# A change to a kernel

A Trainium2 kernel in raw Bass. Each change is traced through the code before it is run; then its result is given, and at the end why.

## The inputs

The reference program's inputs, by name, type and shape:

~~~text
x: float32 [64, 128, 128]
adj: int32 [64, 128, 128]
L0_gnn_Wq: float32 [128, 128]
L0_gnn_bq: float32 [128]
L0_gnn_Wk: float32 [128, 128]
L0_gnn_bk: float32 [128]
L0_gnn_Wv: float32 [128, 128]
L0_gnn_bv: float32 [128]
L0_gnn_Wo: float32 [128, 128]
L0_gnn_bo: float32 [128]
L0_ffn_gamma: float32 [128]
L0_ffn_beta: float32 [128]
L0_ffn_Wr: float32 [128, 8]
L0_ffn_br: float32 [8]
L0_ffn_W1: float32 [8, 128, 256]
L0_ffn_b1: float32 [8, 256]
L0_ffn_W2: float32 [8, 256, 128]
L0_ffn_b2: float32 [8, 128]
~~~

## The kernel

This version passes the check below. Parts that the changes do not touch are left out, as marked.

~~~python
from contextlib import ExitStack
import concourse.bass as bass
from concourse import mybir
F32 = mybir.dt.float32
BF16 = mybir.dt.bfloat16
I32 = mybir.dt.int32
U32 = mybir.dt.uint32
ALU = mybir.AluOpType
ACT = mybir.ActivationFunctionType
AX = mybir.AxisListType.X
MASKED = -1.0e30
EMPTY_ROW = -5.0e29
# ... lines 13 to 16 left out
BLOCKS = 2
TILE = 128 * BLOCKS
SLOT = 32
QUAD = 4
TURN = 8
def wait_from_one(engine, semaphore, value):
    if isinstance(value, int) and value <= 0:
        return
    engine.wait_ge(semaphore, value)
def build(nc, x, adj, Wq, bq, Wk, bk, Wv, bv, Wo, bo, gamma, beta, Wr, br, W1, b1, W2, b2, out):
    G, N, D = x.shape
    E, _, HID = W1.shape
# ... lines 29 to 31 left out
    TURNS = G // TURN
    QUADS = G // QUAD
    TOKENS = G * N
    ROW = D + 2
    REGION = TOKENS + TILE
    TILES = (2 * TOKENS + E * (TILE - 1)) // TILE
    SPARE = BLOCKS * (TILES - 2 * TOKENS // TILE)
    PADS = BLOCKS * E + SPARE
# ... lines 40 to 42 left out
    table = nc.dram_tensor("table", [E * REGION + SPARE * 128, ROW], F32, kind="Internal").ap()
    results = nc.dram_tensor("results", [2 * TOKENS + PADS * 128, D], F32, kind="Internal").ap()
    assert N == 128 and D == 128 and W2.shape[2] == D and G % TURN == 0 and E == 8
    with ExitStack() as ctx:
        def sb(name, shape, dt=F32):
            return ctx.enter_context(nc.sbuf_tensor(name, shape, dt))
# ... lines 49 to 84 left out
        adj_raw = sb("adj_raw", [128, 2, QUAD, N], I32)
# ... lines 86 to 107 left out
        top_i = sb("top_i", [128, QUAD, E], U32)
        top_f = sb("top_f", [128, QUAD, 2])
        gap = sb("gap", [128, QUAD])
        exp_gap = sb("exp_gap", [128, G])
        gates = sb("gates", [128, 2, G])
        pick = sb("pick", [128, 2, QUAD, E])
        picked = sb("picked", [128, QUAD, E], BF16)
        before = sb("before", [128, 128], BF16)
        all_ones = sb("all_ones", [128, 128], BF16)
        base = sb("base", [128, E])
        place = sb("place", [128, QUAD, E])
        placed = sb("placed", [128, 2, QUAD, E])
# ... lines 120 to 127 stand in the diff
        tiles_of = sb("tiles_of", [128, E])
        tiles_upto = sb("tiles_upto", [128, E])
        skip = sb("skip", [128, E])
        tile_no = sb("tile_no", [128, TILES])
        tile_e = sb("tile_e", [128, TILES])
        tile_row = sb("tile_row", [128, TILES])
        tile_tmp = sb("tile_tmp", [128, 2, TILES])
        tile_e_i = sb("tile_e_i", [128, TILES], I32)
        tile_row_i = sb("tile_row_i", [128, TILES], I32)
        ew = sb("ew", [128, E, EW])
        tw = sb("tw", [128, RING, EW])
        t_row = sb("t_row", [128, RING, BLOCKS, ROW])
        t_xnT = sb("t_xnT", [D, RING, TILE])
        t_hid = sb("t_hid", [128, RING, CH, TILE])
        t_y = sb("t_y", [128, RING, BLOCKS, D])
        to_f = sb("to_f", [128, RING, BLOCKS])
        to_i = sb("to_i", [128, RING, BLOCKS], U32)
        both = sb("both", [128, RING, QUAD, 2 * D])
        P = ctx.enter_context(nc.psum_tensor("P", [128, 8, 512], F32))
        P_SCORES, P_T, P_PREP, P_CTX = 0, 4, 6, 7
# ... lines 148 to 152 left out
        s_x = [sem(f"s_x_loaded_{t}") for t in range(TURNS)]
        s_ones = sem("s_ones")
        s_ident0 = sem("s_ident_zeroed")
        s_const = sem("s_constants")
# ... lines 157 to 178 left out
        s_v = sem("s_v_slots")
# ... lines 180 to 207 left out
        s_xn = sem("s_xnT")
        s_lg = sem("s_logits_product")
        s_logit = sem("s_logits")
# ... lines 211 to 215 left out
        s_pl = sem("s_place_chain")
# ... lines 217 to 219 left out
        s_pad_set = sem("s_pad_rows_preset")
        s_spare = sem("s_spare_rows_stored")
        s_pad = sem("s_pad_places")
        s_pad_scat = sem("s_pads_scattered")
# ... lines 224 to 246 left out
        def missing(t, c):
            return isinstance(t, int) and not 0 <= 2 * t + c < QUADS
        def upto(t, c, each=1, more=0):
            return t * (2 * each) + (c * each + more)
        def laps(t, c, each=1, more=0):
            return t * each + (c // 2 * each + more)
        def quad_of(t, c):
            return bass.ds(t * TURN + c * QUAD, QUAD)
# ... lines 255 to 257 left out
        def no_tile(lap, b):
            return isinstance(lap, int) and not 0 <= RING * lap + b < TILES
# ... lines 260 to 268 left out
        def _(sp):
            x_t = x.rearrange("(t g) n d -> t n g d", g=TURN)
            sp.dma_start(X[:, 0:TURN, :], x_t[0]).then_inc(s_x[0], 16)
            sp.dma_start(adj_raw[:, 0], adj_q[0]).then_inc(s_adj[0], 16)
            sp.dma_start(adj_raw[:, 1], adj_q[1]).then_inc(s_adj[1], 16)
            for dst, src in ((wq[:, :], Wq), (wk[:, :], Wk), (wv[:, :], Wv), (wo[:, :], Wo),
                             (bq_col[:, :], col(bq)), (bk_col[:, :], col(bk)), (bv_col[:, :], col(bv)),
                             (bo_row[:, :], row(bo)), (br_row[:, :], row(br))):
                sp.dma_start(dst, src).then_inc(s_w1, 16)
            for t in range(1, TURNS):
                sp.dma_start(X[:, t * TURN:(t + 1) * TURN, :], x_t[t]).then_inc(s_x[t], 16)
            for dst, src in ((gamma_col[:, :], col(gamma)), (beta_col[:, :], col(beta)), (wr[:, :], Wr),
                             (ew[:, :, 0:HID], W1.rearrange("e d h -> d e h")),
                             (ew[:, :, EW_B2:EW_B2 + D], b2.unsqueeze(0).to_broadcast([128, E, D]))):
                sp.dma_start(dst, src).then_inc(s_w2, 16)
            for c in range(CH):
                sp.dma_start(ew[:, :, EW_W2 + c * D:EW_W2 + (c + 1) * D],
                             W2[:, c * 128:(c + 1) * 128, :].rearrange("e p d -> p e d")).then_inc(s_w2, 16)
                sp.dma_start(ew[:, :, EW_B1 + c:EW_B1 + c + 1], b1[:, c * 128:(c + 1) * 128].rearrange("e (p a) -> p e a", a=1),
                             allow_slow_non_contiguous=True).then_inc(s_w2, 16)
            sp.wait_ge(s_pad_set, 3)
            sp.dma_start(table[E * REGION:E * REGION + SPARE * 128, :].rearrange("(i p) c -> p i c", p=128),
                         pad_row[:, BLOCKS * E:PADS, :]).then_inc(s_spare, 16)
            def spread_k(turn, j):
                sp.wait_ge(s_kd_zero, 2)
                sp.wait_ge(s_k, turn * 2 + j + 1)
                for h in range(HEADS):
                    rows = slice(h * HD, (h + 1) * HD)
                    sp.dma_start(k_diag[rows, j, :, h, :], kT[rows, :].rearrange("p (k n) -> p k n", k=QUAD)).then_inc(s_kd[j], 16)
            sp.wait_ge(s_kd_zero, 2)
            spread_k(0, 0)
            def turn_sp(t, last):
                for j in range(2):
                    if not (last and j == 1):
                        spread_k(t + (j + 1) // 2, (j + 1) % 2)
                    if not last:
                        sp.wait_ge(s_kd_zero, 2)
                        sp.wait_ge(s_mask, t * 2 + j + 1)
                        sp.dma_start(adj_raw[:, j], adj_q[t * 2 + (j + 2)]).then_inc(s_adj[j], 16)
            turn_sp(0, False)
# ... lines 309 to 318 stand in the diff
                                      max_val=E * REGION + SPARE * 128 - TILE)
                wait_from_one(sp, s_tT, lap * RING + (b - RING + 1))
                wait_from_one(sp, s_to, lap * RING + (b - RING + 1))
                sp.dma_start(t_row[:, b], table[bass.ds(first, TILE), :].rearrange("(a p) c -> p a c", p=128)).then_inc(s_load[b], 16)
            tile_slots(sp, load_tile, 0)
            for b in range(RING):
                sp.wait_ge(s_ys[b], 16 * BLOCKS * len(range(b, TILES, RING)))
            pairs = results[0:2 * TOKENS, :].rearrange("(q k n i) d -> q n k (i d)", k=QUAD, n=N, i=2)
            def load_both(lap, b):
                sp.wait_ge(s_spare, 16)
                wait_from_one(sp, s_add, lap * (RING * 2 * QUAD) + (b - RING + 1) * 2 * QUAD)
                sp.dma_start(both[:, b], pairs[lap * RING + b]).then_inc(s_both[b], 16)
            for b in range(RING):
                load_both(0, b)
            with sp.Fori(1, QUADS // RING) as lap:
# ... lines 334 to 336 left out
        def _(pool):
            nc.gpsimd.memset(ident[:, :], 0.0).then_inc(s_ident0, 1)
            nc.gpsimd.memset(identb[:, :], 0.0).then_inc(s_ident0, 1)
            pool.wait_ge(s_ident0, 2)
            for m in (ident, identb):
                nc.gpsimd.affine_select(out=m[:, :], in_=m[:, :], compare_op=ALU.not_equal, fill=1.0, base=0,
                                        pattern=[[-1, 128]], channel_multiplier=1).then_inc(s_const, 1)
            nc.gpsimd.iota(iota_e[:, :], pattern=[[1, E]], base=0, channel_multiplier=0,
                           allow_small_or_imprecise_dtypes=True).then_inc(s_const, 1)
            all_rows = pad_row[:, :, :].rearrange("p i c -> p (i c)")
            nc.gpsimd.memset(all_rows, 0.0).then_inc(s_pad_set, 1)
            nc.gpsimd.memset(all_ones[:, :], 1.0).then_inc(s_const, 1)
# ... lines 349 to 362 stand in the diff
            nc.gpsimd.iota(pad_row[:, :, D], pattern=[[128, PADS]], base=2 * TOKENS - 1, channel_multiplier=1,
                           allow_small_or_imprecise_dtypes=True).then_inc(s_pad_set, 1)
            nc.gpsimd.memset(pad_row[:, :, D + 1], -1.0).then_inc(s_pad_set, 1)
            def normalise(t, j):
                quad = bass.ds(t * TURN + QUAD * j, QUAD)
                wide = [128, QUAD, D]
                pool.wait_ge(s_rstd, 1)
                wait_from_one(pool, s_xhatT, t * 2 + j)
                nc.gpsimd.tensor_tensor(xhat[:, :, :], X[:, quad, :], mean[:, quad].unsqueeze(2).to_broadcast(wide),
                                        ALU.subtract).then_inc(s_centred, 1)
                pool.wait_ge(s_rstd, 1)
                pool.wait_ge(s_centred, t * 2 + j + 1)
                nc.gpsimd.tensor_tensor(xhat[:, :, :], xhat[:, :, :], rstd[:, quad].unsqueeze(2).to_broadcast(wide),
                                        ALU.mult).then_inc(s_xhat, 1)
                pool.wait_ge(s_ab, 1)
                nc.gpsimd.tensor_tensor(X[:, quad, :], X[:, quad, :], attn_bias[:, :].unsqueeze(1).to_broadcast(wide),
                                        ALU.add).then_inc(s_xc, 1)
            def normalise2(t, c):
# ... lines 381 to 387 stand in the diff
                pool.wait_ge(s_zm, upto(t, c, 1, 1))
                wait_from_one(pool, s_scat[r], laps(t, c, 16 * 2 * QUAD))
                nc.gpsimd.tensor_tensor(token_row[:, r, :, 0:D], z_mid[:, :, :], rstd2[:, r, :].unsqueeze(2).to_broadcast(wide),
                                        ALU.mult).then_inc(s_z, 1)
            def scatter(t, c):
                if missing(t, c):
                    return
# ... lines 395 to 401 stand in the diff
                        nc.gpsimd.indirect_dma_start(
                            out=table, out_offset=bass.IndirectOffsetOnAxis(ap=place_i[:, r, i, k:k + 1], axis=0),
                            in_=token_row[:, r, k, :], in_offset=None).then_inc(s_scat[r], 16)
            normalise(0, 0)
            normalise(0, 1)
            def turn_pool(t, last):
# ... lines 408 to 431 stand in the diff
                                                 in_=t_y[:, b, a, :], in_offset=None).then_inc(s_ys[b], 16)
            for b in range(RING):
                scatter_tile(1, b)
            with pool.Fori(2, FULL_LAPS + 1) as laps_done:
                for b in range(RING):
                    scatter_tile(laps_done, b)
            for b in range(TILES % RING):
                scatter_tile(FULL_LAPS + 1, b)
        @block.tensor
        def _(pe):
            mm = nc.tensor.matmul
            pe.wait_ge(s_w1, 16 * n_attn_weights)
            pe.wait_ge(s_bvw, 1)
            pe.wait_ge(s_ones, 1)
            pe.wait_ge(s_const, 3)
            mm(P[:, P_CTX, 0:D], bv_wide[:, :], wo[:, :], start=True, stop=False)
            mm(P[:, P_CTX, 0:D], ones_row[:, :], bo_row[:, :], start=False, stop=True)
            mm(P[:, P_CTX, R_LOGIT:R_RANK].rearrange("p (k e) -> p k e", e=E), ones_row[:, :],
               br_row[:, :].unsqueeze(1).to_broadcast([1, QUAD, E]), start=True, stop=True).then_inc(s_ab_mm, 1)
# ... lines 451 to 457 stand in the diff
            def prep_q(t, j):
                pe.wait_ge(s_xT, t * 2 + j + 1)
                mm(P[:, P_PREP, :], wq[:, :], xT[:, :], start=True, stop=True).then_inc(s_qmm, 1)
            def prep_k(t, j):
                pe.wait_ge(s_q, t * 2 + j + 1)
                mm(P[:, P_PREP, :], wk[:, :], xT[:, :], start=True, stop=True).then_inc(s_kmm, 1)
            def prep_v(t, j):
                pe.wait_ge(s_k, t * 2 + j + 1)
# ... lines 466 to 468 left out
            def scores(t, n, half):
# ... lines 470 to 477 left out
                bias = mask_bias[:, j, k, :].unsqueeze(1).to_broadcast([128, HALF, N])
# ... lines 479 to 483 left out
                pe.wait_ge(s_exp, t * TURN + n + 1)
                for half in range(2):
                    wait_from_one(pe, s_pTe, (t * TURN + n) * 2 + (half - 1))
                    for h in range(HALF):
                        last = nc.tensor.transpose(P[:, P_T + half, h * N:(h + 1) * N], probs[:, n % 2, half * HALF + h, :], ident[:, :])
                    last.then_inc(s_pT, 1)
            def context(t, n):
                pe.wait_ge(s_pTe, (t * TURN + n) * 2 + 2)
# ... lines 492 to 505 stand in the diff
                              v_slots[:, n // QUAD, n % QUAD, h, :], probsT[:, h, :], start=True, stop=True,
                              tile_position=(0, slot * SLOT))
                last.then_inc(s_pv, 1)
            def context_back(g):
                pe.wait_ge(s_cr, g + 1)
                for group in range(2):
                    last = nc.tensor.transpose(P[:, P_CTX, group * 128:(group + 1) * 128], ctxT_raw[:, group * N:(group + 1) * N], ident[:, :])
                last.then_inc(s_back, 1)
            def context_turn(g):
                pe.wait_ge(s_norm, g + 1)
                nc.tensor.transpose(P[:, P_CTX, 0:N], ctxn[:, :, :].rearrange("p h d -> p (h d)"), ident[:, :]).then_inc(s_cT, 1)
            def project(g):
                pe.wait_ge(s_cTe, g + 1)
                mm(P[:, P_CTX, 0:D], ctxT[:, :], wo[:, :], start=True, stop=True).then_inc(s_wo, 1)
            def z_transposed(t, c):
# ... lines 521 to 527 stand in the diff
                last.then_inc(s_zT, 1)
            def logits(t, c):
                if missing(t, c):
                    return
                pe.wait_ge(s_w2, 16 * n_expert_weights)
                pe.wait_ge(s_br, 1)
                pe.wait_ge(s_xn, upto(t, c, 1, 1))
                wait_from_one(pe, s_pl, upto(t, c, 4, -2))
                for k in range(QUAD):
                    last = mm(P[:, P_CTX, R_LOGIT + k * E:R_LOGIT + (k + 1) * E], xnT[:, k * N:(k + 1) * N], wr[:, :],
                              start=True, stop=True)
                last.then_inc(s_lg, 1)
# ... lines 540 to 546 stand in the diff
                mm(P[:, P_CTX, R_RANK:R_TOTAL], before[:, :], flat, start=True, stop=False, skip_group_check=True)
                for k in range(1, QUAD):
                    mm(P[:, P_CTX, R_RANK + k * E:R_TOTAL], all_ones[:, :], flat[:, 0:(QUAD - k) * E], start=False,
                       stop=(k == QUAD - 1), skip_group_check=True)
                for k in range(QUAD):
                    last = mm(P[:, P_CTX, R_TOTAL:R_TOTAL + E], all_ones[:, :], flat[:, k * E:(k + 1) * E], start=(k == 0),
                              stop=(k == QUAD - 1), skip_group_check=True)
                last.then_inc(s_rank, 1)
            def turn_pe(t, first, last):
                for n in range(TURN):
                    prev = not (first and n == 0)
                    more = not (last and n + 2 >= TURN)
                    turn_probs(t, n)
                    if prev:
                        context_back(t * TURN + (n - 1))
# ... lines 562 to 568 stand in the diff
                        scores(t, n + 2, 1)
                    if prev:
                        project(t * TURN + (n - 1))
                    j, k = n // QUAD, n % QUAD
                    one, two = (t + (j + 1) // 2, (j + 1) % 2), (t + 1, j)
                    if k == 0 and not (last and j == 1):
                        prep_k(*one)
                    if k == 1 and not (last and j == 1):
                        prep_v(*one)
# ... lines 578 to 587 left out
            prep_q(0, 1)
            for n in range(2):
                for half in range(2):
                    scores(0, n, half)
            turn_pe(0, True, False)
            turn_pe(1, False, False)
            with pe.Fori(2, TURNS - 1) as t:
                turn_pe(t, False, False)
            turn_pe(TURNS - 1, False, True)
# ... lines 597 to 606 stand in the diff
                pe.wait_ge(s_load[b], lap * 16 + 16)
                wait_from_one(pe, s_txn, lap * RING + (b - 1))
                for a in range(BLOCKS):
                    last = nc.tensor.transpose(P[:, P_TT + b % 2, a * 128:(a + 1) * 128], t_row[:, b, a, 0:D], ident[:, :])
                last.then_inc(s_tT, 1)
            def tile_hidden(lap, b):
                pe.wait_ge(s_txn, lap * RING + (b + 1))
                pe.wait_ge(s_tw, lap * RING + (b + 1))
                wait_from_one(pe, s_tg, lap * RING + (b - 1))
                for c in range(CH):
                    mm(P[:, P_TH + b % 2 * CH + c, 0:TILE], tw[:, b, c * 128:(c + 1) * 128], t_xnT[:, b, :],
                       start=True, stop=True).then_inc(s_th, 1)
            def tile_result(lap, b):
# ... lines 620 to 622 left out
                for a in range(BLOCKS):
# ... lines 624 to 634 left out
        def _(act):
# ... lines 636 to 646 left out
            def prep_k(t, j):
                act.wait_ge(s_kmm, t * 2 + j + 1)
                if not (isinstance(t, int) and t == 0 and j == 0):
# ... lines 650 to 666 left out
            def log_std(t, c):
                if missing(t, c):
                    return
                act.wait_ge(s_var2, upto(t, c, 1, 1))
                fn(ln_var[:, :], var2[:, :], ACT.Ln).then_inc(s_lnv, 1)
                act.wait_ge(s_lnv, upto(t, c, 1, 1))
                fn(guess[:, :], ln_var[:, :], ACT.Exp, scale=-0.5).then_inc(s_guess, 1)
            def exp_of_gap(t, c):
                if missing(t, c):
                    return
                act.wait_ge(s_gap, upto(t, c, 1, 1))
                fn(exp_gap[:, quad_of(t, c)], gap[:, :], ACT.Exp).then_inc(s_eg, 1)
            def xn_out(t, c):
                if missing(t, c):
                    return
                act.wait_ge(s_w2, 16 * n_expert_weights)
                act.wait_ge(s_zT, upto(t, c, 1, 1))
                wait_from_one(act, s_lg, upto(t, c))
# ... lines 685 to 690 stand in the diff
                    if not (last and n + 1 >= TURN):
                        exps(t + (n + 1) // TURN, (n + 1) % TURN)
                    j, k = n // QUAD, n % QUAD
# ... lines 694 to 703 stand in the diff
                        prep_q(t + 1, j)
                    raw_out(t, n)
            nc.scalar.preload_act_table_set("natural_log_exp_and_others")
            prep_xT(0, 0)
            prep_q(0, 0)
            prep_k(0, 0)
            prep_xT(0, 1)
            prep_q(0, 1)
            exps(0, 0)
            turn_act(0, True, False)
            turn_act(1, False, False)
            with act.Fori(2, TURNS - 1) as t:
# ... lines 716 to 725 stand in the diff
                fn(t_xnT[:, b, :], P[:, P_TT + b % 2, 0:TILE], ACT.Identity, bias=beta_col[:, 0:1],
                   scale=gamma_col[:, 0:1]).then_inc(s_txn, 1)
            def tile_gelu(lap, b):
                wait_from_one(act, s_ty, lap * RING + (b - RING + 1))
                for c in range(CH):
                    act.wait_ge(s_th, lap * (RING * CH) + (b * CH + c + 1))
                    last = fn(t_hid[:, b, c, :], P[:, P_TH + b % 2 * CH + c, 0:TILE], ACT.Gelu,
                              bias=tw[:, b, EW_B1 + c:EW_B1 + c + 1])
                last.then_inc(s_tg, 1)
# ... lines 735 to 740 left out
            def store(q):
                act.wait_ge(s_w2, 16 * n_expert_weights)
                act.wait_ge(s_add, q * (2 * QUAD) + 2 * QUAD)
                act.dma_start(out_q[q], X[:, bass.ds(q * QUAD, QUAD), :]).then_inc(s_out, 16)
            with act.Fori(0, QUADS) as q:
                store(q)
            act.wait_ge(s_out, 16 * QUADS)
        @block.vector
        def _(dve):
# ... lines 750 to 760 left out
            def mean_and_m2():
# ... lines 762 to 765 left out
                then(v.tensor_tensor(mean[:, :], me, mo, ALU.add))
                then(v.tensor_scalar(mean[:, :], mean[:, :], 0.5, None, ALU.mult))
                then(v.tensor_tensor(tmp_a[:, :], stats[:, :, 2], stats[:, :, 5], ALU.add))
                then(v.scalar_tensor_tensor(out=tmp_a[:, :], in0=tmp_a[:, :], scalar=1.0 / D, in1=tmp_b[:, :],
                                            op0=ALU.mult, op1=ALU.add))
            for t in range(TURNS):
                dve.wait_ge(s_x[t], 16)
                for g in range(t * TURN, (t + 1) * TURN):
                    last = v.bn_stats(stats[:, g, :], X[:, g, :])
            last.then_inc(s_stat, 1)
            dve.wait_ge(s_stat, 1)
            mean_and_m2()
            v.tensor_scalar(tmp_a[:, :], tmp_a[:, :], EPS, None, ALU.add).then_inc(s_var, 1)
            dve.wait_ge(s_w1, 16 * n_attn_weights)
            v.tensor_copy(bv_wide[:, :], bv_col[:, 0:1].to_broadcast([128, 128])).then_inc(s_bvw, 1)
            dve.wait_ge(s_std, 1)
            v.reciprocal(rstd[:, :], tmp_b[:, :]).then_inc(s_rstd, 1)
# ... lines 783 to 789 stand in the diff
                wait_from_one(dve, s_sc, t * 16 + (8 * j - 8))
                v.tensor_scalar(mask_bias[:, j], adj_raw[:, j], 0.0, MASKED, ALU.is_equal, ALU.mult).then_inc(s_mask, 1)
            def v_out(t, j):
                dve.wait_ge(s_vmm, t * 2 + j + 1)
                wait_from_one(dve, s_pv, t * TURN + (QUAD * j - QUAD))
                v.tensor_copy(v_slots[:, j, :, :, 0:HD].rearrange("p k h d -> p (k h) d"),
                              P[:, P_PREP, :].rearrange("p (a d) -> p a d", d=HD)).then_inc(s_v, 1)
            def score_banks(n):
                first = P_SCORES + 2 * (n % 2)
                return P[:, first:first + 2, :].rearrange("p b (h m) -> p (b h) m", h=HALF)
# ... lines 800 to 804 left out
            def less_max(t, n):
                dve.wait_ge(s_max, t * TURN + n + 1)
                wait_from_one(dve, s_pT, (t * TURN + n) * 2 - 2)
                m = row_max[:, n, :].unsqueeze(2).to_broadcast([128, HEADS, N])
                v.tensor_tensor(probs[:, n % 2], score_banks(n), m, ALU.subtract).then_inc(s_sub, 1)
            def normalise(g):
# ... lines 811 to 814 left out
                v.tensor_tensor(ctxn[:, :, :], back[:, :, 0:HD], rden[:, :].unsqueeze(2).to_broadcast([128, HEADS, HD]),
                                ALU.mult).then_inc(s_norm, 1)
            def residual(t, n):
# ... lines 818 to 820 left out
                xg = X[:, bass.ds(g, 1), :].rearrange("p a d -> p (a d)")
                v.tensor_tensor(xg, P[:, P_CTX, 0:D], xg, ALU.add).then_inc(s_res, 1)
# ... lines 823 to 825 left out
            def flag_rows(t):
                dve.wait_ge(s_max, t * TURN + TURN)
                v.tensor_scalar(no_edge[:, bass.ds(t * TURN, TURN)], row_max[:, :, 0], EMPTY_ROW, HUGE, ALU.is_le,
                                ALU.mult).then_inc(s_edge, 1)
            def variance(t, c):
                if missing(t, c):
# ... lines 832 to 836 left out
                v.tensor_tensor(m2_sum[:, :], stats2[:, r, :, 2], stats2[:, r, :, 5], ALU.add).then_inc(s_ln2, 1)
                v.tensor_tensor(mean_sum[:, :], me, mo, ALU.add).then_inc(s_ln2, 1)
# ... lines 839 to 844 left out
                v.scalar_tensor_tensor(out=m2_sum[:, :], in0=m2_sum[:, :], scalar=1.0 / D, in1=mean_gap[:, :],
                                       op0=ALU.mult, op1=ALU.add).then_inc(s_ln2, 1)
                dve.wait_ge(s_ln2, upto(t, c, 7, 5))
                v.tensor_scalar(var2[:, :], m2_sum[:, :], 1.0 + EPS, EPS * EPS, ALU.mult, ALU.add).then_inc(s_var2, 1)
            def refine(t, c):
                if missing(t, c):
                    return
                dve.wait_ge(s_guess, upto(t, c, 1, 1))
                dve.wait_ge(s_var2, upto(t, c, 1, 1))
                v.tensor_tensor(newton[:, :], guess[:, :], guess[:, :], ALU.mult).then_inc(s_ln2, 1)
                dve.wait_ge(s_ln2, upto(t, c, 7, 6))
                v.scalar_tensor_tensor(out=newton[:, :], in0=newton[:, :], scalar=-0.5, in1=var2[:, :],
                                       op0=ALU.mult, op1=ALU.mult).then_inc(s_ln2, 1)
                dve.wait_ge(s_ln2, upto(t, c, 7, 7))
                v.scalar_tensor_tensor(out=rstd2[:, c % 2, :], in0=newton[:, :], scalar=1.5, in1=guess[:, :],
                                       op0=ALU.add, op1=ALU.mult).then_inc(s_rstd2, 1)
            def route(t, c):
                if missing(t, c):
                    return
                r = c % 2
                dve.wait_ge(s_lg, upto(t, c, 1, 1))
                v.tensor_tensor(logit[:, :, :], P[:, P_CTX, R_LOGIT:R_RANK].rearrange("p (k e) -> p k e", e=E),
                                br_wide[:, :, :], ALU.add).then_inc(s_logit, 1)
                dve.wait_ge(s_br, 1)
                dve.wait_ge(s_logit, upto(t, c, 1, 1))
                for k in range(QUAD):
                    last = v.max(top[:, k, :], logit[:, k, :])
                last.then_inc(s_rt, 1)
                dve.wait_ge(s_rt, upto(t, c, 4, 1))
                wait_from_one(dve, s_eg, upto(t, c))
                v.tensor_tensor(gap[:, :], top[:, :, 1], top[:, :, 0], ALU.subtract).then_inc(s_gap, 1)
                for k in range(QUAD):
                    last = v.max_index(top_i[:, k, :], top[:, k, :], logit[:, k, :])
                last.then_inc(s_rt, 1)
                dve.wait_ge(s_rt, upto(t, c, 4, 2))
                v.tensor_copy(top_f[:, :, :], top_i[:, :, 0:2]).then_inc(s_rt, 1)
                dve.wait_ge(s_rt, upto(t, c, 4, 3))
                for i in range(2):
                    last = v.tensor_tensor(pick[:, i], iota_e[:, :].unsqueeze(1).to_broadcast([128, QUAD, E]),
                                           top_f[:, :, i].unsqueeze(2).to_broadcast([128, QUAD, E]), ALU.is_equal)
                last.then_inc(s_rt, 1)
                v.tensor_copy(token_row[:, r, :, D + 1], top_f[:, :, 0])
                dve.wait_ge(s_rt, upto(t, c, 4, 4))
                wait_from_one(dve, s_rank, upto(t, c))
                v.tensor_tensor(picked[:, :, :], pick[:, 0], pick[:, 1], ALU.add).then_inc(s_pick, 1)
            def places(t, c):
                if missing(t, c):
                    return
                dve.wait_ge(s_rank, upto(t, c, 1, 1))
                v.tensor_tensor(place[:, :, :], P[:, P_CTX, R_RANK:R_TOTAL].rearrange("p (k e) -> p k e", e=E),
                                base[:, :].unsqueeze(1).to_broadcast([128, QUAD, E]), ALU.add).then_inc(s_pl, 1)
                dve.wait_ge(s_pl, upto(t, c, 4, 1))
                v.tensor_tensor(base[:, :], P[:, P_CTX, R_TOTAL:R_TOTAL + E], base[:, :], ALU.add).then_inc(s_pl, 1)
                dve.wait_ge(s_pl, upto(t, c, 4, 2))
                v.tensor_tensor(placed[:, :, :, :], pick[:, :, :, :], place[:, :, :].unsqueeze(1).to_broadcast([128, 2, QUAD, E]),
                                ALU.mult).then_inc(s_pl, 1)
                dve.wait_ge(s_pl, upto(t, c, 4, 3))
                v.reduce_sum(place_f[:, :, :], placed[:, :, :, :], AX).then_inc(s_pl, 1)
                dve.wait_ge(s_pl, upto(t, c, 4, 4))
                v.tensor_copy(place_i[:, c % 2], place_f[:, :, :]).then_inc(s_place, 1)
            def turn_dve(t, first, last):
                for n in range(TURN):
                    if n == TURN - 1:
                        flag_rows(t)
                    prev = not (first and n == 0)
                    more = not (last and n + 1 >= TURN)
                    nxt = (t + (n + 1) // TURN, (n + 1) % TURN)
                    j, k = n // QUAD, n % QUAD
                    if more:
                        maxima(*nxt)
                    if prev:
# ... lines 916 to 921 stand in the diff
                        residual(*((t, n - 1) if n else (t - 1, TURN - 1)))
                    if k == 1 and not (last and j == 1):
# ... lines 924 to 934 stand in the diff
            maxima(0, 0)
            less_max(0, 0)
            turn_dve(0, True, False)
            turn_dve(1, False, False)
            with dve.Fori(2, TURNS - 1) as t:
                turn_dve(t, False, False)
# ... lines 941 to 959 stand in the diff
            next_table(v.tensor_copy(tiles_of[:, :], tiles_i[:, :]))
            v.tensor_scalar(skip[:, :], tiles_of[:, :], -float(TILE), float(REGION), ALU.mult, ALU.add)
            next_table(v.tensor_copy(tiles_upto[:, 0:1], tiles_of[:, 0:1]))
            for e in range(1, E):
                next_table(v.tensor_tensor(tiles_upto[:, e:e + 1], tiles_upto[:, e - 1:e], tiles_of[:, e:e + 1], ALU.add))
            v.tensor_scalar(tile_row[:, :], tile_no[:, :], float(TILE), None, ALU.mult)
            next_table(v.tensor_scalar(tile_e[:, :], tile_no[:, :], tiles_upto[:, 0:1], None, ALU.is_ge))
            for e in range(E):
                if e:
                    v.scalar_tensor_tensor(out=tile_e[:, :], in0=tile_no[:, :], scalar=tiles_upto[:, e:e + 1],
                                           in1=tile_e[:, :], op0=ALU.is_ge, op1=ALU.add)
                next_table(v.tensor_scalar(tile_tmp[:, e % 2, :], tile_no[:, :], tiles_upto[:, e:e + 1], skip[:, e:e + 1],
                                           ALU.is_ge, ALU.mult))
                next_table(v.tensor_tensor(tile_row[:, :], tile_row[:, :], tile_tmp[:, e % 2, :], ALU.add))
# ... lines 974 to 976 left out
            def tile_out(lap, b):
# ... lines 978 to 980 left out
                wait_from_one(dve, s_ys[b], lap * (16 * BLOCKS))
                v.tensor_copy(to_i[:, b], to_f[:, b])
                v.tensor_tensor(t_y[:, b], P[:, P_TY + b % 2, 0:TILE].rearrange("p (a d) -> p a d", d=D),
                                tw[:, b, EW_B2:EW_B2 + D].unsqueeze(1).to_broadcast([128, BLOCKS, D]), ALU.add).then_inc(s_y[b], 1)
            def tile_weights(lap, b):
                e = dve.value_load(tile_e_i[0:1, bass.ds(lap * RING + b, 1)], min_val=0, max_val=E - 1)
                wait_from_one(dve, s_y[b], lap)
                wait_from_one(dve, s_ty, lap * RING + (b - RING + 1))
                v.tensor_copy(tw[:, b, :], ew[:, bass.ds(e, 1), :].rearrange("p a c -> p (a c)")).then_inc(s_tw, 1)
            def tile_to(lap, b):
                dve.wait_ge(s_load[b], lap * 16 + 16)
                wait_from_one(dve, s_y[b], lap)
                v.scalar_tensor_tensor(out=to_f[:, b], in0=t_row[:, b, :, D + 1], scalar=tile_e[:, bass.ds(lap * RING + b, 1)],
                                       in1=t_row[:, b, :, D], op0=ALU.not_equal, op1=ALU.add).then_inc(s_to, 1)
# ... lines 995 to 1005 left out
            dve.wait_ge(s_eg, QUADS)
            dve.wait_ge(s_edge, TURNS)
            v.tensor_scalar(tmp_a[:, :], exp_gap[:, :], 1.0, None, ALU.add)
            next_gate(v.tensor_scalar(no_edge[:, :], no_edge[:, :], HUGE, 0.0, ALU.mult, ALU.mult))
            next_gate(v.reciprocal(tmp_b[:, :], tmp_a[:, :]))
            next_gate(v.tensor_tensor(gates[:, 0], tmp_b[:, :], no_edge[:, :], ALU.add))
            next_gate(v.tensor_tensor(gates[:, 1], gates[:, 0], exp_gap[:, :], ALU.mult))
            def add_both(lap, b):
                dve.wait_ge(s_both[b], lap * 16 + 16)
                for i in range(2):
                    for k in range(QUAD):
                        g = lap * (RING * QUAD) + (b * QUAD + k)
                        xg = X[:, bass.ds(g, 1), :].rearrange("p a d -> p (a d)")
                        if i:
                            dve.wait_ge(s_add, lap * (RING * 2 * QUAD) + (b * 2 * QUAD + k + 1))
                        v.scalar_tensor_tensor(out=xg, in0=both[:, b, k, i * D:(i + 1) * D], scalar=gates[:, i, bass.ds(g, 1)],
                                               in1=xg, op0=ALU.mult, op1=ALU.add).then_inc(s_add, 1)
            with dve.Fori(0, QUADS // RING) as lap:
# ... lines 1024 to 1043 left out
~~~

## The check

Each version is built for the chip and then run in the instruction-level simulator with its race detector on. The run must end, and the outputs must be finite and agree with the reference within bounds. A version can fail by a data race, a semaphore race, a deadlock, NaN or inf, wrong values, a read of memory that it has not written, or a refusal by the build. The simulator fills memory that was never written with NaN and refuses most reads of bytes that still belong to an earlier tile.

## Change 1, to the kernel above

~~~diff
--- before.py
+++ after.py
@@ -120,8 +120,7 @@
         place_f = sb("place_f", [128, 2, QUAD])
         place_i = sb("place_i", [128, 2, 2, QUAD], U32)
         pad_row = sb("pad_row", [128, PADS, ROW])
-        part_f = sb("part_f", [128, BLOCKS])
-        pad_i = sb("pad_i", [128, BLOCKS, E], U32)
+        pad_i = sb("pad_i", [128, E], I32)
         region = sb("region", [128, E])
         count_i = sb("count_i", [128, E], I32)
         tiles_i = sb("tiles_i", [128, E], I32)
@@ -309,10 +308,15 @@
             with sp.Fori(1, TURNS - 1) as t:
                 turn_sp(t, False)
             turn_sp(TURNS - 1, True)
+            sp.wait_ge(s_pad, 1)
+            for e in range(E):
+                first = sp.value_load(pad_i[0:1, e:e + 1], min_val=e * REGION, max_val=e * REGION + TOKENS)
+                sp.dma_start(table[bass.ds(first, TILE), :].rearrange("(a p) c -> p a c", p=128),
+                             pad_row[:, BLOCKS * e:BLOCKS * (e + 1), :]).then_inc(s_pad_scat, 16)
             for r in range(2):
                 sp.wait_ge(s_scat[r], 16 * 2 * QUAD * (QUADS // 2))
             sp.wait_ge(s_spare, 16)
-            sp.wait_ge(s_pad_scat, 16 * BLOCKS * E)
+            sp.wait_ge(s_pad_scat, 16 * E)
             sp.wait_ge(s_tab, 1)
             def load_tile(lap, b):
                 first = sp.value_load(tile_row_i[0:1, bass.ds(lap * RING + b, 1)], min_val=0,
@@ -349,14 +353,12 @@
             nc.gpsimd.memset(token_step[:, :], float(TOKEN_STEP)).then_inc(s_const, 1)
             nc.gpsimd.iota(region[:, :], pattern=[[REGION, E]], base=0, channel_multiplier=0,
                            allow_small_or_imprecise_dtypes=True).then_inc(s_const, 1)
-            nc.gpsimd.iota(part_f[:, :], pattern=[[128, BLOCKS]], base=0, channel_multiplier=1,
-                           allow_small_or_imprecise_dtypes=True).then_inc(s_const, 1)
             nc.gpsimd.iota(tile_no[:, :], pattern=[[1, TILES]], base=0, channel_multiplier=0,
                            allow_small_or_imprecise_dtypes=True).then_inc(s_const, 1)
             for r in range(2):
                 nc.gpsimd.iota(token_row[:, r, :, D], pattern=[[2 * N, QUAD]], base=r * QUAD * N * 2 - TOKEN_STEP,
                                channel_multiplier=2, allow_small_or_imprecise_dtypes=True).then_inc(s_const, 1)
-            pool.wait_ge(s_const, 10)
+            pool.wait_ge(s_const, 9)
             nc.gpsimd.affine_select(out=before[:, :], in_=all_ones[:, :], compare_op=ALU.is_gt, fill=0.0, base=0,
                                     pattern=[[1, 128]], channel_multiplier=-1).then_inc(s_const, 1)
             pool.wait_ge(s_pad_set, 1)
@@ -381,7 +383,7 @@
                 if missing(t, c):
                     return
                 r, wide = c % 2, [128, QUAD, D]
-                pool.wait_ge(s_const, 11)
+                pool.wait_ge(s_const, 10)
                 pool.wait_ge(s_rstd2, upto(t, c, 1, 1))
                 nc.gpsimd.tensor_tensor(z_mid[:, :, :], X[:, quad_of(t, c), :], mean2[:, r, :].unsqueeze(2).to_broadcast(wide),
                                         ALU.subtract).then_inc(s_zm, 1)
@@ -395,7 +397,7 @@
                 r = c % 2
                 pool.wait_ge(s_place, upto(t, c, 1, 1))
                 nc.gpsimd.tensor_tensor(token_row[:, r, :, D], token_row[:, r, :, D], token_step[:, :], ALU.add).then_inc(s_token, 1)
-                pool.wait_ge(s_const, 11)
+                pool.wait_ge(s_const, 10)
                 pool.wait_ge(s_token, upto(t, c, 1, 1))
                 for i in range(2):
                     for k in range(QUAD):
@@ -408,24 +410,18 @@
                 for j in range(2):
                     if not last:
                         normalise(t + 1, j)
-                    scatter(t, j - 3)
                     normalise2(t, j - 1)
+                    scatter(t, j - 2)
             turn_pool(0, False)
             turn_pool(1, False)
             with pool.Fori(2, TURNS - 1) as t:
                 turn_pool(t, False)
             turn_pool(TURNS - 1, True)
-            for c in range(3):
-                scatter(TURNS, c - 3)
+            for c in range(2):
                 normalise2(TURNS, c - 1)
-            pool.wait_ge(s_pad, 1)
-            pool.wait_ge(s_pad_set, 3)
-            for e in range(E):
-                for a in range(BLOCKS):
-                    nc.gpsimd.indirect_dma_start(out=table, out_offset=bass.IndirectOffsetOnAxis(ap=pad_i[:, a, e:e + 1], axis=0),
-                                                 in_=pad_row[:, BLOCKS * e + a, :], in_offset=None).then_inc(s_pad_scat, 16)
+                scatter(TURNS, c - 2)
             def scatter_tile(laps_done, b):
-                pool.wait_ge(s_const, 11)
+                pool.wait_ge(s_const, 10)
                 pool.wait_ge(s_y[b], laps_done)
                 for a in range(BLOCKS):
                     nc.gpsimd.indirect_dma_start(out=results, out_offset=bass.IndirectOffsetOnAxis(ap=to_i[:, b, a:a + 1], axis=0),
@@ -451,7 +447,7 @@
             def prep_xT(t, j):
                 pe.wait_ge(s_xhat, t * 2 + j + 1)
                 wait_from_one(pe, s_v, t * 2 + j)
-                wait_from_one(pe, s_xn, t * 2 + (j - 3))
+                wait_from_one(pe, s_xn, t * 2 + j)
                 for k in range(QUAD):
                     last = nc.tensor.transpose(P[:, P_PREP, k * N:(k + 1) * N], xhat[:, k, :], ident[:, :])
                 last.then_inc(s_xhatT, 1)
@@ -492,14 +488,14 @@
                 pe.wait_ge(s_v, t * 2 + n // QUAD + 1)
                 wait_from_one(pe, s_res, t * TURN + n)
                 j, k = n // QUAD, n % QUAD
-                if k == 0 and not missing(t, j - 3):
-                    pe.wait_ge(s_logit, upto(t, j - 3, 1, 1))
+                if k == 0 and not missing(t, j - 2):
+                    pe.wait_ge(s_logit, upto(t, j - 2, 1, 1))
                 if k == 1:
-                    ranks(t, j - 3)
-                if k == 2 and not missing(t, j - 3):
-                    pe.wait_ge(s_pl, upto(t, j - 3, 4, 2))
+                    ranks(t, j - 2)
+                if k == 2 and not missing(t, j - 2):
+                    pe.wait_ge(s_pl, upto(t, j - 2, 4, 2))
                 if k == 3:
-                    logits(t, j - 2)
+                    logits(t, j - 1)
                 for h in range(HEADS):
                     slot, group = h % HALF, h // HALF
                     last = mm(P[slot * SLOT:(slot + 1) * SLOT, P_CTX, group * N:(group + 1) * N],
@@ -521,7 +517,7 @@
                 if missing(t, c):
                     return
                 pe.wait_ge(s_z, upto(t, c, 1, 1))
-                pe.wait_ge(s_v, upto(t, c, 1, 4) if not isinstance(t, int) else min(upto(t, c, 1, 4), QUADS))
+                pe.wait_ge(s_v, upto(t, c, 1, 3) if not isinstance(t, int) else min(upto(t, c, 1, 3), QUADS))
                 wait_from_one(pe, s_xn, upto(t, c))
                 for k in range(QUAD):
                     last = nc.tensor.transpose(P[:, P_PREP, k * N:(k + 1) * N], token_row[:, c % 2, k, 0:D], ident[:, :])
@@ -540,7 +536,7 @@
             def ranks(t, c):
                 if missing(t, c):
                     return
-                pe.wait_ge(s_const, 11)
+                pe.wait_ge(s_const, 10)
                 pe.wait_ge(s_pick, upto(t, c, 1, 1))
                 wait_from_one(pe, s_place, upto(t, c))
                 flat = picked[:, :, :].rearrange("p k e -> p (k e)")
@@ -562,7 +558,7 @@
                     if more:
                         scores(t, n + 2, 0)
                     if n % QUAD == 2:
-                        z_transposed(t, n // QUAD - 2)
+                        z_transposed(t, n // QUAD - 1)
                     if prev:
                         context_turn(t * TURN + (n - 1))
                     if more:
@@ -597,10 +593,10 @@
             context_back(G - 1)
             context_turn(G - 1)
             project(G - 1)
-            for c in range(3):
-                ranks(TURNS, c - 3)
-                z_transposed(TURNS, c - 2)
-                logits(TURNS, c - 2)
+            for c in range(2):
+                ranks(TURNS, c - 2)
+                z_transposed(TURNS, c - 1)
+                logits(TURNS, c - 1)
             pe.wait_ge(s_res, G)
             pe.wait_ge(s_place, QUADS)
             def tile_transposed(lap, b):
@@ -685,6 +681,8 @@
                 fn(xnT[:, :], P[:, P_PREP, :], ACT.Identity, bias=beta_col[:, 0:1], scale=gamma_col[:, 0:1]).then_inc(s_xn, 1)
             def turn_act(t, first, last):
                 for n in range(TURN):
+                    if n % QUAD == 1:
+                        log_std(t, n // QUAD - 1)
                     probs_out(t, n)
                     if not (first and n == 0):
                         context_out(t * TURN + (n - 1))
@@ -694,10 +692,9 @@
                     if k == 0 and not (last and j == 1):
                         prep_k(t + (j + 1) // 2, (j + 1) % 2)
                     if k == 1:
-                        log_std(t, j - 1)
-                        exp_of_gap(t, j - 3)
+                        exp_of_gap(t, j - 2)
                     if k == 2:
-                        xn_out(t, j - 2)
+                        xn_out(t, j - 1)
                     if k == 2 and not last:
                         prep_xT(t + 1, j)
                     if k == 3 and not last:
@@ -716,10 +713,10 @@
                 turn_act(t, False, False)
             turn_act(TURNS - 1, False, True)
             context_out(G - 1)
-            for c in range(3):
+            for c in range(2):
                 log_std(TURNS, c - 1)
-                exp_of_gap(TURNS, c - 3)
-                xn_out(TURNS, c - 2)
+                exp_of_gap(TURNS, c - 2)
+                xn_out(TURNS, c - 1)
             def tile_xn(lap, b):
                 act.wait_ge(s_tT, lap * RING + (b + 1))
                 wait_from_one(act, s_th, (lap * RING + (b - RING + 1)) * CH)
@@ -783,7 +780,7 @@
             dve.wait_ge(s_ab_mm, 1)
             v.tensor_copy(attn_bias[:, :], P[:, P_CTX, 0:D]).then_inc(s_ab, 1)
             v.tensor_copy(br_wide[:, :, :].rearrange("p k e -> p (k e)"), P[:, P_CTX, R_LOGIT:R_RANK]).then_inc(s_br, 1)
-            dve.wait_ge(s_const, 11)
+            dve.wait_ge(s_const, 10)
             then(v.tensor_copy(base[:, :], region[:, :]))
             def mask(t, j):
                 dve.wait_ge(s_adj[j], t * 16 + 16)
@@ -916,6 +913,8 @@
                         normalise(t * TURN + (n - 1))
                     if more:
                         less_max(*nxt)
+                    if k == 1:
+                        refine(t, j - 1)
                     if k == 0 and not (last and j == 1):
                         mask(t + (j + 1) // 2, (j + 1) % 2)
                     if prev:
@@ -924,11 +923,9 @@
                         v_out(t + (j + 1) // 2, (j + 1) % 2)
                     if k == 0:
                         variance(t, j - 1)
-                        route(t, j - 3)
-                    if k == 1:
-                        refine(t, j - 1)
+                        route(t, j - 2)
                     if k == 2:
-                        places(t, j - 3)
+                        places(t, j - 2)
             mask(0, 0)
             dve.wait_ge(s_v_ones, 1)
             v_out(0, 0)
@@ -941,19 +938,18 @@
             turn_dve(TURNS - 1, False, True)
             normalise(G - 1)
             residual(TURNS - 1, TURN - 1)
-            for c in range(3):
+            for c in range(2):
                 variance(TURNS, c - 1)
-                route(TURNS, c - 3)
                 refine(TURNS, c - 1)
-                places(TURNS, c - 3)
+                route(TURNS, c - 2)
+                places(TURNS, c - 2)
             tables = [0]
             def next_table(ins):
                 tables[0] += 1
                 ins.then_inc(s_tb, 1)
                 dve.wait_ge(s_tb, tables[0])
             dve.wait_ge(s_pl, 4 * QUADS)
-            v.tensor_tensor(pad_i[:, :, :], base[:, :].unsqueeze(1).to_broadcast([128, BLOCKS, E]),
-                            part_f[:, :].unsqueeze(2).to_broadcast([128, BLOCKS, E]), ALU.add).then_inc(s_pad, 1)
+            v.tensor_copy(pad_i[:, :], base[:, :]).then_inc(s_pad, 1)
             next_table(v.scalar_tensor_tensor(out=count_i[:, :], in0=base[:, :], scalar=TILE - 1.0, in1=region[:, :],
                                               op0=ALU.add, op1=ALU.subtract))
             next_table(v.tensor_scalar(tiles_i[:, :], count_i[:, :], TILE.bit_length() - 1, None, ALU.logical_shift_right))
~~~

### Trace

1. Hunks in order, what each touches.
 - Buffers: `part_f` goes. `pad_i` becomes `[128, E]` I32.
 - SP: eight direct stores of `pad_row` blocks into `table` at loaded offsets. `s_pad_scat` target becomes `16 * E`.
 - Pool setup: one iota fewer. `s_const` waits go 10 to 9 and 11 to 10.
 - Pool turn: `normalise2(t, j - 1)` now comes before `scatter(t, j - 2)`. The indirect pad stores go. The epilogue has two rounds.
 - PE `prep_xT`: the `s_xn` wait changes from `t * 2 + (j - 3)` to `t * 2 + j`.
 - PE `context`, `z_transposed`, the call at `n % QUAD == 2` and the epilogue: each `c` is one quad later. The `s_v` offset goes from 4 to 3.
 - ACT: `log_std` moves to the head of `n % QUAD == 1`. `exp_of_gap` and `xn_out` shift by one.
 - DVE: `refine` moves before `residual`. `route` and `places` shift. `pad_i` becomes a copy of `base`.

2. Pad stores. `before` keeps entries where column minus partition is positive, so ranks count from zero and the final `base[e]` is the first free row. The old rows were `base + 128*a + p`, and `"(a p) c -> p a c"` gives the same rows. The largest start is `e*REGION + TOKENS`, and adding TILE gives `(e+1)*REGION`, so the store stays in its region. Token rows lie below `base[e]`, so no token scatter shares bytes with it. `pad_i` is written by DVE with `.then_inc(s_pad, 1)` and read after `sp.wait_ge(s_pad, 1)`. `pad_row` is covered by the earlier `sp.wait_ge(s_pad_set, 3)` on SP. Eight stores of 16 make 128, which matches `16 * E`. I32 is a plain integer source for `value_load`, as `tile_row_i` is.

3. `s_const` count. Two identity selects, `iota_e`, `all_ones`, `token_step`, `region`, `tile_no` and two `token_row` iotas make 9. The `before` select makes 10. Both new constants agree.

4. Is `token_row[r]` free when `normalise2` writes it? At turn t, half j the quad is q = 2t+j-1. Quad q-2 = 2t+j-3 is scattered in the previous half by `scatter(.., j - 2)`, so it is already issued. For c = -1, `laps` asks (t-1)*128. Odd quads 1 to 2t-3 number t-1, so the count is reachable. At the end `normalise2(TURNS, -1)` asks (TURNS-1)*128, which quad 2*TURNS-3 completes in the last turn. The Pool swap holds.

5. DVE and ACT around `refine`. DVE at n = 4j+1 waits for `s_guess`. ACT runs `log_std(t, j - 1)` at the head of its own n = 4j+1, after `variance` at DVE n = 4j. ACT's n = 4j needs context(4j), which needs `s_res` and `s_logit` from DVE n = 4j. No cycle appears there. The overwrite of `rstd2[:, c % 2]` by `refine(q)` comes after `route(q-2)`, whose `s_lg` wait follows `s_z` of q-2, so the Pool read is over.

6. P_CTX ordering. `logits(t, j - 1)` runs at context 4j+3 and waits for `s_pl` 4*(2t+j-1)-2, the second place op of quad 2t+j-2. DVE issues that at n = 4j+2. `route` of the same quad comes at the next k == 0, after `residual`. `ranks` waits for `s_pick`, and context k == 2 waits for the second place op. Bank reads and writes alternate as the waits demand.

7. P_PREP ordering, first the `s_v` wait. After `prep_v` at k == 1 of half j, `s_v` can reach 2t+j+2. `z_transposed(t, j - 1)` asks 2t+(j-1)+3 = 2t+j+2. These are equal, and the end is capped by `min(..., QUADS)`.

8. Now the `s_xn` wait in `prep_xT`. Its arguments name the quad being prepared: it waits for `s_xhat` `t * 2 + j + 1`, and ACT calls `prep_xT(0, 0)`, `prep_xT(0, 1)`, then `prep_xT(t + 1, j)`. Can `s_xn` reach `t * 2 + j` when PE gets there?
 - `prep_xT(0, 0)`: value 0, no wait.
 - `prep_xT(0, 1)`: value 1. `wait_from_one` skips only values `<= 0`, so PE waits for `s_xn >= 1`.
 - `prep_xT(1, 0)` in turn 0: value 2.
 The old offsets gave -3, -2 and -1 for these, none of them a wait.

9. Who raises `s_xn` to 1? The printed increment is in `xn_out`, which first waits `act.wait_ge(s_zT, upto(t, c, 1, 1))`. For quad 0, `s_zT` comes from `z_transposed(0, 0)` on PE, called at `n // QUAD - 1` with n = 6 of `turn_pe(0, True, False)`. It also needs `s_z` of quad 0, hence `variance(0, 0)` on DVE at n = 4, after residuals of graphs 0 to 3, each needing a `project` on PE. All of that follows the PE prologue.

10. Could `prep_xT(0, 1)` come later on PE? The lines before `prep_q(0, 1)` are left out. But the printed `prep_q(0, 1)` waits for `s_xT` 2, which ACT's prologue `prep_xT(0, 1)` supplies from P_PREP contents that PE must transpose first. So that transpose belongs ahead of `prep_q(0, 1)`, before `turn_pe(0, ...)`. PE waits there for an increment that only its own later instructions allow.

11. Steady state, with the call position taken from ACT's k == 2. At turn t, half j, `prep_xT(t + 1, j)` asks for 2t+2+j, while quads 0 to 2t+j-1 have passed `xn_out`, a count of 2t+j. The request is two too high at every place, so a start past the prologue would stop as well.

12. Weighing. Pad stores, `s_const` counts and the shifted router stages close. The `s_xn` threshold does not: PE stops in its prologue on every schedule. ACT then waits for the transpose, DVE for scores, and SP and Pool follow. No address or value fault is met before that. The forecast is a hang, with PE at `s_xn >= 1`.

Verdict before the run: it deadlocks (chance of passing: 3 in 100).

### Result

The version deadlocked.

~~~text
DeadlockException: Deadlock detected!
simulate(): machine quiescent with 26 timeline(s) still parked — deadlock:
  core 0 I-1117: parked on SemWait { wait: SyncWait { sync_type: semaphore, id: 166, ant_name: Some("s_xnT"), wait_mode: sem_ge_imm, wait_value: Some(1), wait_reg: None }, receive_overhead_ns: 29 }
  core 0 I-2937: parked on SemWait { wait: SyncWait { sync_type: semaphore, id: 128, ant_name: Some("s_xhatT"), wait_mode: sem_ge_imm, wait_value: Some(2), wait_reg: None }, receive_overhead_ns: 4 }
  core 0 I-3806: parked on SemWait { wait: SyncWait { sync_type: semaphore, id: 138, ant_name: Some("s_scores"), wait_mode: sem_ge_imm, wait_value: Some(2), wait_reg: None }, receive_overhead_ns: 7 }
[cut]
~~~

## Trying a fix

Steps 8 to 11 found this fault: I-1117 is parked on `s_xnT` at `wait_value: Some(1)`, the `prep_xT(0, 1)` threshold. A repair needs the reachable step 11 count, `2t+j`; for quad `2(t+1)+j` that is offset `j - 2`, which keeps P_PREP protected.

~~~diff
--- before.py
+++ after.py
@@ -448,5 +448,5 @@
                 pe.wait_ge(s_xhat, t * 2 + j + 1)
                 wait_from_one(pe, s_v, t * 2 + j)
-                wait_from_one(pe, s_xn, t * 2 + j)
+                wait_from_one(pe, s_xn, t * 2 + (j - 2))
                 for k in range(QUAD):
                     last = nc.tensor.transpose(P[:, P_PREP, k * N:(k + 1) * N], xhat[:, k, :], ident[:, :])
~~~

The prologue values become -2 and -1, and `prep_xT(1, 0)` gets 0, so none waits. `prep_xT(1, 1)` asks for 1, supplied by quad 0 from `z_transposed` at n = 6. Each later call asks for exactly the transposes already issued, so P_PREP is not overwritten early. The likely call position rests on left-out lines, and the shifted router or the direct pad stores could hide a second fault; both recount cleanly. Chance of passing: 88 in 100.

The patched version passed the check.

The pass confirms that the hang is gone and that no second fault shows in this check; the patched version was not run on a chip. The patch cures the fault: offset `j - 2` follows the move of `z_transposed` by one quad, gives up no part of the change, and leaves no printed place to mend. That each count matches the transposes issued rests on a guess at the left-out call positions. No run tested the other hunks alone.

## Why change 1 failed

The rule comes from the code: an in-order queue cannot wait for an increment that needs its own later instruction. Before the change, `j - 3` matched `z_transposed(t, j - 2)`: `prep_xT(t + 1, j)` asked for 2t + j - 1, the quads already transposed. The Trainium skill's page on debugging hangs lists unsatisfiable semaphore waits as a cause, so a chip would hang too (not run).

The trace in hindsight. The forecast of a hang was right. Steps 8 and 9 decided it: the value 1 for `prep_xT(0, 1)`, and its only printed source behind n = 6.

Step 6 is false where it says "`route` of the same quad comes at the next k == 0", with "the same quad" read as the last one that it names, 2t+j-2. `route(t, j - 2)` runs at k == 0 of the same half, before `places(t, j - 2)` at k == 2; the next k == 0 routes quad 2t+j-1.

Step 10 inferred the position of `prep_xT(0, 1)`, in left-out prologue lines, from the printed `prep_q(0, 1)`; the parked `s_xnT` >= 1 supports it. Step 11 took the PE position from ACT; its excess of two equals the repair's offset. The patched version supports the closings of steps 2 to 5 and 7, and the order that step 6 meant to show, only as far as this check reaches.

To carry over. When a change moves pipeline stages by a quad and rewrites a wait threshold, put the prologue calls into it and check that no increment asked for needs work that the waiting queue issues only after that wait.
